# A change to a kernel

A Trainium2 kernel in raw Bass. Each change is traced through the code before it is run; then its result is given, and at the end why.

## The inputs

From the reference program:

~~~python
kernel_name = 'mk_flamingo_gated_d2_seqx_r8_46d15c'
~~~

The reference program's inputs, by name, type and shape:

~~~text
x: float32 [2, 256, 128]
ctx_1024: float32 [2, 512, 128]
mask_1x1xSxS2_bk0: bool [1, 1, 256, 512]
mask_BxSxS2_bk1: bool [2, 256, 512]
g_xattn: float32 [2]
g_ffn: float32 [2]
L0_xattn_Wq: float32 [128, 128]
L0_xattn_bq: float32 [128]
L0_xattn_Wk: float32 [128, 128]
L0_xattn_bk: float32 [128]
L0_xattn_Wv: float32 [128, 128]
L0_xattn_bv: float32 [128]
L0_xattn_Wo: float32 [128, 128]
L0_xattn_bo: float32 [128]
L0_ffn_weight: float32 [128, 128]
L1_xattn_W_Q: float32 [1024, 128]
L1_xattn_b_Q: float32 [1024]
L1_xattn_W_K: float32 [1024, 128]
L1_xattn_b_K: float32 [1024]
L1_xattn_W_V: float32 [1024, 128]
L1_xattn_b_V: float32 [1024]
L1_xattn_W_out: float32 [128, 1024]
L1_xattn_b_out: float32 [128]
L1_ffn_Wg: float32 [128, 32]
L1_ffn_W1: float32 [32, 128, 64]
L1_ffn_W2: float32 [32, 64, 128]
L1_ffn_W3: float32 [32, 128, 64]
L1_ffn_Ws1: float32 [128, 128]
L1_ffn_Ws2: float32 [128, 128]
L1_ffn_Ws3: float32 [128, 128]
~~~

## The kernel

This version passes the check below. Parts that the changes do not touch are left out, as marked.

~~~python
import concourse.bass as bass
from concourse import mybir
from contextlib import ExitStack
F32 = mybir.dt.float32
F32R = mybir.dt.float32r
BF16 = mybir.dt.bfloat16
U8 = mybir.dt.uint8
ALU = mybir.AluOpType
ACT = mybir.ActivationFunctionType
X = mybir.AxisListType.X
P = 128
B, SQ, SK = 2, 256, 512
TOK = B * SQ
NT = TOK // P
NC = B * SK // P
NQ = SQ // P
NK = SK // P
LN_EPS = 1e-5
COL, NCOLS = {}, 0
for _name, _n in (("bq0", 1), ("bk0", 1), ("bq00", 1), ("bk00", 1), ("bq1", 8), ("bk1", 8), ("gates", 4), ("lo_k", 1), ("lo_q", 1),
                  ("neg_half", 4), ("bv0", 1), ("bv1", 8)):
    COL[_name], NCOLS = slice(NCOLS, NCOLS + _n), NCOLS + _n
FAR = 1.7e38
EXPERTS, HID, TOP = 32, 64, 4
CAP = 4 * TOK * TOP // EXPERTS
PAIRS = EXPERTS // 2
HALVES = PAIRS + 1
LEAD = 6
NS, NP, NCOL = 3, 6, 8
NV = 4
NV1 = 3
NKQ = 3
class Block:
    def __init__(self, m, layer, b, g, first):
        self.m, self.layer, self.b, self.g, self.first = m, layer, b, g, first
        self.heads, self.width, self.depth = ((4, 32, 8), (2, 64, 64))[layer]
        self.groups = (4, 8)[layer]
        self.units = self.heads * NQ
        self.end = first + self.units
        last = layer == 1 and b == B - 1 and g == self.groups - 1
        self.mix_at = self.end + (1 if last else (2, 3)[layer])
        late = layer == 1 and b == B - 1 and g >= self.groups - 2
        self.copy_at = self.mix_at + (2 if layer == 1 and not late else 1)
        self.out_at = self.copy_at + (0 if last else 1)
def make_blocks():
    blocks, first = [], 0
    for layer in range(2):
        for b in range(B):
            for g in range((4, 8)[layer]):
                blocks.append(Block(len(blocks), layer, b, g, first))
                first = blocks[-1].end
    return blocks
BLOCKS = make_blocks()
TOTAL = BLOCKS[-1].end
EXPERTS_AT = TOTAL - 1
QUADS = PAIRS // 2
STEPS = QUADS + 1
LN01_AT = 6
L1_AT = BLOCKS[8].first
Y_DONE = {(k.layer, k.b): k.out_at + 1 for k in BLOCKS if k.g == k.groups - 1}
LATE_JOBS = {"ln": 7, "logits": 8, "rank": 11, "turn_gate": 14}
LATE_ROUTER = {3: (0, 1), 5: (3,), 9: (6, 10), 11: (11, 12)}
HIDDEN_AT = {e: (e,) for e in range(2 * STEPS)}
HIDDEN_AT.update({STEPS: (), STEPS + 1: (STEPS, STEPS + 1)})
JOB_BANKS = 4
TWO_BANKS_AT = 60
def make_plan():
    before = [("k", 0), ("ln", 0, 0), ("kn", 0), ("q", 0), ("qn", 0)]
    plan = {1: [("v0", 0)]}
    for k in BLOCKS[8:]:
        plan.setdefault(k.first - (14 if k.m == 9 else 12 if k.m == 10 else 13 if k.g or k.b else 15), []).append(("k", k.m))
        plan.setdefault(k.first - (12 if k.m == 8 else 11), []).append(("q", k.m))
    for n, name in enumerate(("kn", "qn", "v0")):
        plan.setdefault(LN01_AT + (7, 9, 15)[n], []).append((name, 1))
    for two in range(8):
        for half in range(2):
            plan.setdefault(BLOCKS[8 + 2 * two].first - 4 + 4 * half, []).append(("v1", two, half))
# ... lines 78 to 82 left out
        for o, job in ((1, ("turn_x", b)), (3, ("rotate", b)), (7, ("turn_xq", b)), (9, ("ffn", b)),
                       (14, ("ln", 2, b))):
            plan.setdefault(Y_DONE[0, b] + o, []).append(job)
    after = {}
# ... lines 87 to 110 left out
    after = {o: tuple(js) for o, js in after.items()}
    return before, plan, after, number, place, highs
BEFORE, PLAN, AFTER, NUMBER, PLACE, HIGHS = make_plan()
SECOND_BANK = next(j for j in PLACE if PLACE[j] == (1, 1))
MORE_ON_ACT = (36, 40, 42, 46, 48, 68, 70, 78, 80, 102, 110, 112)
GATE_SLOTS = 4
RING = 3
LAG = 3
WEIGHTS_AT = dict(zip((88, 90, 92, 94, 96, 98, 106, 107, 109, 110, 112, 113, 115, 116, 118, 119, 122, 123, 124, 125, 126, 127), range(22)))
WEIGHTS_LATER = {0: (22,), 1: (23, 24), 2: (25, 26)}
def on_act(u):
    return u % 2 == 1 or u in MORE_ON_ACT
SPLIT_AT = dict(zip((23, 33, 42, 49, 54, 58, 62, 66, 70, 74, 77, 80),
                    [("ctx", 0), ("ctx", 1)] + [("w1", g) for g in range(8)] + [("ctx", 2), ("ctx", 3)]))
EXPERT_PIECES = (slice(0, 6), slice(6, 12), slice(12, HALVES))
PIECES_FROM = 14
MASKS_AT = (16, 26, 35, 41)
VALUES_AT = {4: (0, (0, 1, 2, 3)), 28: (1, (0, 1)), 37: (1, (2, 3))}
def mixes(k):
    return k.b + 1 if k.layer == 0 else k.m - 5
def turns_of_stack0(m):
    return m // 4 + (1 if m % 4 else 0)
def turns_of_stack(m):
    return (m - 8) // NKQ + 1
def turn_home(u):
    return u % 3 if u < L1_AT else u % 2
def score_home(u):
    return u % 3 if u < L1_AT else (u + 1) % 2
def maxed_before(u):
    return max((v + 1 for v in range(u) if score_home(v) == score_home(u)), default=0)
def copies_before(i, u):
    return (u - i + 2) // 3
def unit(u):
    k = [k for k in BLOCKS if k.first <= u < k.end][0]
    return (k, *divmod(u - k.first, NQ))
def build(nc, a, out):
    ctx = ExitStack()
    with ctx:
        def sb(name, shape, dt=F32):
            return ctx.enter_context(nc.sbuf_tensor(name, shape, dt))
        def sem(name):
            return ctx.enter_context(nc.semaphore(name))
        bank = [ctx.enter_context(nc.psum_tensor(f"bank{i}", [P, 512], F32)) for i in range(8)]
# ... lines 154 to 158 left out
        u_bank, v_bank, moe_bank = (bank[0], bank[2]), (bank[1], bank[3], bank[5]), (bank[4], bank[7])
        ident = sb("ident", [P, P])
# ... lines 161 to 167 left out
        tanh_g = sb("tanh_g", [P, 4])
        warm = sb("warm", [P, 1])
        x_sb = sb("x_sb", [P, NT, P])
# ... lines 171 to 178 left out
        tmp = sb("tmp", [P, NQ, P])
# ... lines 180 to 246 left out
        def w1_part(n, g):
            return (w1_early if g < 4 else w1_late)[:, g % 4, n, :, :]
        def w1_values(n, g):
            return (w1_early if g < 4 else w1_late)[:, g % 4:g % 4 + 2, n, 2, :]
# ... lines 251 to 256 left out
        yT = tmp[:, :, :].rearrange("p t c -> p (t c)")
# ... lines 258 to 262 left out
        def expert_step(low, which, d):
            if d < QUADS:
                return homes[3 * d + which][:, 256 * low:256 * low + 256]
            c = 256 * (which % 2) + 128 * low
            return homes[3 * d + which // 2][:, c:c + 128]
        def expert_part(low, which, p):
            d, i = divmod(p, 2)
            return expert_step(low, which, d)[:, i * P:(i + 1) * P]
# ... lines 271 to 309 left out
        y_used = sem("y_used")
# ... lines 311 to 315 left out
        late_sc_ready = sem("late_sc_ready")
        sel_ready = sem("sel_ready")
        wgt_ready = sem("wgt_ready")
        gate_staged = sem("gate_staged")
        gate_loaded = [sem(f"gate_loaded{i}") for i in range(GATE_SLOTS)]
        u_ready = sem("u_ready")
        v_ready = sem("v_ready")
        silu_ready = sem("silu_ready")
        prod_ready = sem("prod_ready")
        hid_ready = sem("hid_ready")
        high_hid_ready = sem("high_hid_ready")
        low_hid_ready = sem("low_hid_ready")
        last_low_ready = sem("last_low_ready")
        weights_split = sem("weights_split")
        yT_ready = sem("yT_ready")
        y_turned = sem("y_turned")
        down_done = sem("down_done")
        stored = sem("stored")
        BY_DVE, BY_POOL = ((0, 0), (3, 1)), ((0, 1), (2, 0), (2, 1), (3, 0))
        LN = {(0, 0): 0, (0, 1): 1, (1, 0): 2, (2, 0): 3, (1, 1): 4, (2, 1): 5, (3, 0): 6, (3, 1): 7}
        def ln_tiles(n, b):
            return range(NQ * b, NQ * b + NQ)
        def normed_rows(n, b):
            return (xn_ready, NQ * (BY_DVE.index((n, b)) + 1)) if (n, b) in BY_DVE else (xn_by_pool, NQ * (BY_POOL.index((n, b)) + 1))
        def gated(e):
            return e + 1 - (e + 1) // STEPS
        def jobs_done(groups):
            return 1 + max(n for j, n in NUMBER.items() if (j[0] in ("k", "q") and j[1] - 16 in groups)
                           or (j[0] == "v1" and 2 * j[1] - 8 in groups))
        def freed(job):
            return job_free[PLACE[job][0]], PLACE[job][1] + 1
        staged_k = nc.dram_tensor("staged_k", (B, P, 2, SK), F32R, kind="Internal").ap()
        staged_gate = nc.dram_tensor("staged_gate", (B, PAIRS, 2, SQ), F32, kind="Internal").ap()
        staged_q = nc.dram_tensor("staged_q", (B, P, 4, SQ), F32R, kind="Internal").ap()
        block = ctx.enter_context(nc.Block())
        @block.sync
        def _(sp):
            sp.dma_start(x_sb[:, 0:NQ, :], a["x"][:, 0:NQ, :]).then_inc(ld["x0"], 16)
            sp.dma_start(ctxT[:, 0:SK], a["ctxT"][:, 0:SK]).then_inc(ld["ctx0"], 16)
            sp.dma_start(w0T[:, 0:2, :], a["w0T"][:, 0:2, :]).then_inc(ld["w0"], 16)
            sp.dma_start(fw[:, :], a["L0_ffn_weight"]).then_inc(ld["fw"], 16)
            sp.dma_start(m0_u8[:, :, :], a["mask0"]).then_inc(ld["m0"], 16)
            sp.dma_start(w0T[:, 2:4, :], a["w0T"][:, 2:4, :]).then_inc(ld["w0v"], 16)
            sp.dma_start(x_sb[:, NQ:NT, :], a["x"][:, NQ:NT, :]).then_inc(ld["x1"], 16)
            sp.dma_start(ctxT[:, SK:2 * SK], a["ctxT"][:, SK:2 * SK]).then_inc(ld["ctx1"], 16)
            sp.dma_start(bo0[:, :], a["L0_xattn_bo"].partition_broadcast(P)).then_inc(ld["bo0"], 16)
            sp.dma_start(had[:, :], a["hadamard"]).then_inc(ld["had"], 16)
            def stage_k0(b):
                sp.wait_ge(*freed(("kn", b)))
                for low, src in ((0, k1_high[:, b, :]), (1, k1_low[:, b, :])):
                    sp.dma_start(staged_k[b, :, low, :].bitcast(F32), src.bitcast(F32)).then_inc(k_staged[b], 16)
            def stage_q0(b):
                sp.wait_ge(*freed(("qn", b)))
                for low in range(2):
                    sp.dma_start(staged_q[b, :, low::2, :].bitcast(F32),
                                 q1_split[:, b, low, :].bitcast(F32).unsqueeze(1).to_broadcast([P, 2, SQ])).then_inc(q_staged[b], 16)
            def stack_k0(k):
                i, c = k.m % 4, 32 * k.g
                sp.wait_ge(k_staged[k.b], 32)
                if k.m >= 4:
                    sp.wait_ge(scored, BLOCKS[k.m - 4].end)
                sp.dma_start(k0[:, i, :].bitcast(F32),
                             staged_k[k.b, c:c + 32, :, :].bitcast(F32).rearrange("c j k -> (c j) k").unsqueeze(1)
                             .to_broadcast([64, 2, SK])).then_inc(stacked0[i], 16)
            def stack_q0(k):
                i, c = k.m % 4, 32 * k.g
                sp.wait_ge(q_staged[k.b], 32)
                if k.m >= 4:
                    sp.wait_ge(scored, BLOCKS[k.m - 4].end)
                for h in range(4):
                    sp.dma_start(q0[32 * h:32 * h + 32, i, h, :].bitcast(F32),
                                 staged_q[k.b, c + 8 * h:c + 8 * h + 8, :, :].bitcast(F32)
                                 .rearrange("c j q -> (c j) q")).then_inc(stacked0[i], 16)
# ... lines 389 to 405 left out
            def stack_k(k):
                i, s = k.m % 2, k.m % NKQ
                sp.wait_ge(*freed(("k", k.m)))
                sp.wait_ge(scored, BLOCKS[k.m - NKQ].end)
                for h in range(2):
                    sp.dma_start(k1_both[own[h], s, h, :].bitcast(F32), k1_low[own[h], i, :].bitcast(F32)).then_inc(k_stacked[s][h], 16)
                    sp.dma_start(k1_both[own[1 - h], s, h, :].bitcast(F32), k1_high[own[h], s, :].bitcast(F32)).then_inc(k_stacked[s][h], 16)
            def stack_q(k):
                i, s = k.m % 2, k.m % NKQ
                sp.wait_ge(high_ready, HIGHS["q", k.m])
                sp.wait_ge(scored, BLOCKS[k.m - NKQ].end)
                for h in range(2):
                    sp.dma_start(q1[own[h], s, h, :, :].bitcast(F32),
                                 q1_split[own[h], i, 0, :].bitcast(F32).unsqueeze(1).to_broadcast([64, 2, SQ])).then_inc(q_stacked[s][h], 16)
                    if h == 0:
                        sp.wait_ge(*freed(("q", k.m)))
                    sp.dma_start(q1_both[own[1 - h], s, h, :].bitcast(F32),
                                 q1_split[own[h], i, 1, :].bitcast(F32)).then_inc(q_stacked[s][h], 16)
# ... lines 424 to 429 left out
                            w, name, part = (we1, we3, we2)[n % 3], ("we1", "we3", "we2")[n % 3], EXPERT_PIECES[n // 3]
                            sp.wait_ge(job_done, NUMBER["out", B - 1] + 1)
                            sp.wait_ge(ctx_split, 2 * B)
                            sp.wait_ge(w1_split, 8)
                            sp.wait_ge(mask_ready[1], B * NQ)
                            sp.dma_start(w[:, part, :], a[name][:, part, :]).then_inc(ld[f"moe{n // 3}"], 16)
            def load_gates(b, d):
                n = b * QUADS + d
                if n >= GATE_SLOTS:
                    b_old, d_old = divmod(n - GATE_SLOTS, QUADS)
                    sp.wait_ge(hid_ready, b_old * STEPS + d_old + 1)
                for h in range(2):
                    sp.dma_start(gate_rows[n % GATE_SLOTS][own[h], :].rearrange("p (i t) -> p i t", i=2),
                                 staged_gate[b, 2 * d:2 * d + 2, h, :].partition_broadcast(HID)).then_inc(gate_loaded[n % GATE_SLOTS], 16)
            def store(b):
                sp.wait_ge(y_used, 3 + b)
                sp.dma_start(out.rearrange("b (t p) d -> p b t d", p=P)[:, b, :, :],
                             x_sb[:, NQ * b:NQ * b + NQ, :]).then_inc(stored, 16)
            sp.wait_ge(job_done, jobs_done(range(8)))
            for b in range(B):
                sp.wait_ge(*freed(("turn_gate", b)))
                sp.dma_start(staged_gate[b].rearrange("p h t -> (p h) t"), gateT[b]).then_inc(gate_staged, 16)
                sp.wait_ge(gate_staged, 16 * (b + 1))
                for d in range(QUADS):
                    load_gates(b, d)
            for b in range(B):
                store(b)
            sp.wait_ge(stored, 16 * B)
        @block.gpsimd
        def _(pool):
            late = [0]
            def publish_late(ins):
                late[0] += 1
                ins.then_inc(late_ready, 1)
                pool.wait_ge(late_ready, late[0])
            def power_of(n, b):
                pool.wait_ge(var_ready, LN[n, b] + 1)
                ts = ln_tiles(n, b)
                cols = slice(ts[0], ts[-1] + 1)
                pool.tensor_tensor(rstd[:, cols], veps[:, cols], neg_half[:, cols], ALU.pow).then_inc(rstd_ready, 1)
            def rows_of(n, b):
                if (n, b) in BY_POOL:
                    pool.wait_ge(rstd_ready, LN[n, b] + 1)
                    for i in ln_tiles(n, b):
                        pool.tensor_scalar(xn[:, i, :], x_sb[:, i, :], mv[:, i, 0:1], rstd[:, i:i + 1],
                                           ALU.subtract, ALU.mult).then_inc(xn_by_pool, 1)
            def rstd_of(n, b):
                power_of(n, b)
                rows_of(n, b)
            def norm(u):
                pool.wait_ge(recipped, u + 1)
                p = probs[:, u % NP, :]
                pool.tensor_scalar(p, p, rsum[:, u % NCOL:u % NCOL + 1], 1.0, ALU.mult, ALU.mult).then_inc(normed, 1)
            splits = [0]
            def split(high, low, full, ready):
                splits[0] += 1
                pool.tensor_scalar(high, full, 1.0, 1.0, ALU.mult, ALU.mult).then_inc(split_step, 1)
                pool.wait_ge(split_step, splits[0])
                pool.tensor_tensor(low, full, high.bitcast(F32), ALU.subtract).then_inc(ready, 1)
            def split_part(what, n):
                if what == "ctx":
                    if n % 2 == 0:
                        pool.wait_ge(ld[f"ctx{n // 2}"], 16)
                    c = slice(n * SQ, (n + 1) * SQ)
                    split(ctx_high[:, c], ctx_low[:, c], ctxT[:, c], ctx_split)
                else:
                    pool.wait_ge(ld["w1"], 16)
                    if n == 4:
                        pool.wait_ge(scored, TOTAL // 2)
                    split(w1_part(0, n), w1_part(1, n), w1_full[:, n, :, :], w1_split)
# ... lines 500 to 514 left out
            def low_hid(e):
                if e >= 2 * STEPS - 2:
                    return
                cols = 2 * SQ if e % STEPS < QUADS else SQ
                pool.wait_ge(high_hid_ready, e + 1)
                if e >= RING:
                    pool.wait_ge(down_done, e + 1 - RING)
                pool.tensor_tensor(hid_low[:, e % RING, 0:cols], hidT[:, e % RING, 0:cols], hid_high[:, e % RING, 0:cols].bitcast(F32),
                                   ALU.subtract).then_inc(low_hid_ready, 1)
# ... lines 524 to 530 left out
            pool.wait_ge(ld["m0"], 16)
            pool.tensor_scalar(mask0[:, :, :], m0_u8[:, :, :], FAR, -FAR, ALU.mult, ALU.add).then_inc(mask_ready[0], 1)
            publish_late(pool.memset(q0[:, 2:4, :, :].bitcast(F32), 0.0))
            publish_late(pool.memset(val[:, 1:NV, :, :], 0.0))
            def values(b, g):
                if b:
                    pool.wait_ge(mixed, g + 1)
                pool.wait_ge(*freed(("v0", b)))
                cols_of = [x[:, :, :].rearrange("p k (h j c) -> p k h j c", h=4, j=4)[:, :, :, g, :] for x in (val[:, g, :, :], v_flat)]
                pool.tensor_scalar(cols_of[0], cols_of[1], 1.0, 1.0, ALU.mult, ALU.mult).then_inc(val_ready, 1)
            def scale_bias(layer):
                pool.wait_ge(tanh_ready, 1)
                pool.wait_ge(*((ld["bo1"], 32) if layer else (ld["bo0"], 16)))
                bo = (bo0, bo1)[layer]
                pool.tensor_scalar(bo[:, :], bo[:, :], tanh_g[:, layer:layer + 1], 1.0, ALU.mult, ALU.mult).then_inc(bias_scaled, 1)
            def add_bias(layer, b):
                pool.wait_ge(bias_scaled, layer + 1)
                pool.wait_ge(*normed_rows(2 * layer, b))
                x = x_sb[:, NQ * b:NQ * b + NQ, :]
                pool.tensor_tensor(x, x, (bo0, bo1)[layer][:, :].unsqueeze(1).to_broadcast([P, NQ, P]), ALU.add).then_inc(biased, 1)
            for t in range(-LEAD, TOTAL):
                for b in range(B):
# ... lines 553 to 600 left out
        def _(act):
# ... lines 602 to 604 left out
            def exp(u):
                act.wait_ge(maxed, u + 1)
                if u >= NP:
                    act.wait_ge(turned, u - NP + 1)
                if u >= NCOL:
                    act.wait_ge(recipped, u - NCOL + 1)
                c = u % NCOL
                act.activation(probs[:, u % NP, :], masked[:, u % NS, :], ACT.Exp, scale=-1.0,
                               bias=neg_max[:, c:c + 1], accum_out=sums[:, c:c + 1]).then_inc(exped, 1)
            def copy_turned(u):
                k, h, qt = unit(u)
                act.wait_ge(turned, u + 1)
                if k.m >= 2:
                    act.wait_ge(mixed, k.m - 1)
                i = turn_home(u)
                act.activation(probsT[:, k.m % 2, h, :, qt * P:qt * P + P],
                               (turn_bank if k.layer else turn_bank0)[i][:, :].rearrange("p (k q) -> p k q", q=P),
                               ACT.Copy).then_inc((copied if k.layer else copied0)[i], 1)
            def mix_copy(k):
                n = mixes(k)
                act.wait_ge(mixed, k.m + 1)
                if n in (3, 4):
                    act.wait_ge(job_done, NUMBER["out", n - 3] + 1)
                elif n > 4:
                    act.wait_ge(projected_out, n - 4)
                bias = bv1[:, k.g:k.g + 1] if k.layer else bv0[:, 0:1]
                act.activation(mixT[:, n % 2, :], mix_bank[:, 0:SQ], ACT.Identity, bias=bias).then_inc(mix_copied, 1)
            def job(j):
                name, n = j[0], NUMBER[j]
                if name in ("v0", "v1", "ffn", "rank", "rotate", "out") or j == ("ln", 0, 0):
# ... lines 635 to 663 left out
                elif name == "ln":
                    ts = ln_tiles(*j[1:])
                    c = slice(ts[0] * P, (ts[-1] + 1) * P)
                    if j[1] == 2:
                        act.activation(x1_high[:, c], job_bank[:, 0:SQ], ACT.Copy).then_inc(x1_high_ready, 1)
                    elif j[1] == 3:
                        act.activation(xnT[:, 0, c], job_bank[:, 0:SQ], ACT.Copy).then_inc(half_done, 1)
                        act.activation(x1_high[:, c], job_bank[:, 0:SQ], ACT.Copy).then_inc(x1_high_ready, 1)
                    else:
                        act.activation(xnT[:, j[1] % 3, c], job_bank[:, 0:SQ], ACT.Copy).then_inc(free, 1)
                elif name == "turn_x":
                    act.activation(xnT[:, 1, j[1] * SQ:(j[1] + 1) * SQ], job_bank[:, 0:SQ], ACT.Copy).then_inc(free, 1)
                elif name == "turn_fw":
                    act.activation(fwT[:, :], job_bank[:, 0:P], ACT.Copy).then_inc(free, 1)
                elif name == "turn_xq":
                    act.activation(xqT[:, :], job_bank[:, 0:SQ], ACT.Copy).then_inc(free, 1)
                elif name == "logits":
                    if j[1]:
# ... lines 682 to 693 left out
                elif name == "turn_gate":
                    act.activation(gateT[j[1]], job_bank[0:EXPERTS, 0:SQ], ACT.Copy).then_inc(free, 1)
            act.wait_ge(warm_ready, 1)
            act.activation(warm[:, :], warm[:, :], ACT.Exp)
            act.wait_ge(ld["cols"], 16)
            for j in BEFORE:
                job(j)
            act.activation(tanh_g[:, :], gates[:, :], ACT.Tanh).then_inc(tanh_ready, 1)
            def attend(t):
                for k in BLOCKS:
                    if t == k.copy_at and (k.layer or k.g == 3):
                        mix_copy(k)
                for j in PLAN.get(t - 1, ()):
                    job(j)
                if 0 <= t + LEAD - 2 < TOTAL:
                    exp(t + LEAD - 2)
                if 0 <= t - 1 < TOTAL and on_act(t - 1):
                    copy_turned(t - 1)
            for t in range(-LEAD, EXPERTS_AT):
                attend(t)
                if t == EXPERTS_AT - 1:
                    act.activation(warm[:, :], warm[:, :], ACT.Silu)
            def high_hid(e):
                cols = 2 * SQ if e % STEPS < QUADS else SQ
                act.wait_ge(hid_ready, e + 1)
                if e >= RING:
                    act.wait_ge(down_done, e + 1 - RING)
                act.activation(hid_high[:, e % RING, 0:cols], hidT[:, e % RING, 0:cols], ACT.Copy).then_inc(high_hid_ready, 1)
            def copy_y(b):
                act.wait_ge(down_done, (b + 1) * STEPS)
                if b:
                    act.wait_ge(y_turned, b)
                act.activation(yT, moe_bank[b][:, 0:SQ], ACT.Copy).then_inc(yT_ready, 1)
            for b in range(B):
                for p in range(HALVES):
                    e, n = b * STEPS + p // 2, b * HALVES + p
                    if b == 0 and p % 2 == 0:
                        attend(EXPERTS_AT + p)
                        attend(EXPERTS_AT + p + 1)
                    if p % 2 == 0:
                        wide = 2 * SQ if p < PAIRS else SQ
                        act.wait_ge(u_ready, e + 1)
                        if e >= 2:
                            act.wait_ge(hid_ready, e - 1)
                        act.activation(silu[:, e % 2, 0:wide], u_bank[e % 2][:, 0:wide], ACT.Silu).then_inc(silu_ready, 1)
                        if n + 1 == LATE_JOBS["ln"]:
                            job(("ln", 3, 1))
                        if n == LATE_JOBS["logits"] + 2:
                            job(("logits", 1))
                        if n == LATE_JOBS["turn_gate"] - 2:
                            job(("turn_gate", 1))
                        for done in HIDDEN_AT.get(e - 1, ()):
                            high_hid(done)
                    if n == HALVES + 7:
                        copy_y(0)
            high_hid(2 * STEPS - 1)
            copy_y(1)
        @block.vector
        def _(dve):
            steps = [0]
            def step(ins):
                steps[0] += 1
                ins.then_inc(dve_step, 1)
                dve.wait_ge(dve_step, steps[0])
            def steps_of(instructions):
                for ins in instructions:
                    steps[0] += 1
                    ins.then_inc(dve_step, 1)
                dve.wait_ge(dve_step, steps[0])
            def ln_stats(n, b):
                ts = ln_tiles(n, b)
                steps_of([dve.bn_stats(stats[:, t, :], x_sb[:, t, :]) for t in ts])
                steps_of([dve.bn_aggr(mv[:, t, :], stats[:, t, :]) for t in ts])
                cols = slice(ts[0], ts[-1] + 1)
                dve.tensor_scalar(veps[:, cols], mv[:, cols, 1], LN_EPS, None, ALU.add).then_inc(var_ready, 1)
            def ln_norm(n, b):
                dve.wait_ge(rstd_ready, LN[n, b] + 1)
                for t in ln_tiles(n, b):
                    dve.tensor_scalar(xn[:, t, :], x_sb[:, t, :], mv[:, t, 0:1], rstd[:, t:t + 1],
                                      ALU.subtract, ALU.mult).then_inc(xn_ready, 1)
            def add_y(layer, b, gate):
                x = x_sb[:, NQ * b:NQ * b + NQ, :]
                y = (job_banks[PLACE["out", b][0]][:, 0:SQ] if layer == 0 else moe_bank[0][:, 0:SQ] if layer == 2
                     else y_bank[:, b * SQ:b * SQ + SQ]).rearrange("p (t c) -> p t c", c=P)
                used, n = freed(("out", b)) if layer == 0 else (y_used, 2 * layer + b - 1)
                if layer < 2:
                    dve.wait_ge(biased, (1, 2, 3, 4)[2 * layer + b])
                dve.scalar_tensor_tensor(out=x, in0=y, scalar=tanh_g[:, gate:gate + 1], in1=x,
                                         op0=ALU.mult, op1=ALU.add).then_inc(used, 1)
                dve.wait_ge(used, n)
            def mask_max(u):
                k, h, qt = unit(u)
                dve.wait_ge(scored, u + 1)
                if u >= NS:
                    dve.wait_ge(exped, u - NS + 1)
                mask = mask0[:, qt, :] if k.layer == 0 else mask1[:, k.b, qt, :]
                c = u % NCOL
                dve.tensor_tensor_reduce(out=masked[:, u % NS, :], in0=score_bank[score_home(u)][:, :], in1=mask,
                                         scale=-float(k.depth) ** -0.5, scalar=3.0e38, op0=ALU.add, op1=ALU.min,
                                         accum_out=neg_max[:, c:c + 1]).then_inc(maxed, 1)
            def recip(u):
                c = u % NCOL
                dve.wait_ge(exped, u + 1)
                if u >= NCOL:
                    dve.wait_ge(normed, u - NCOL + 1)
                dve.reciprocal(rsum[:, c:c + 1], sums[:, c:c + 1]).then_inc(recipped, 1)
            def copy_turned(u):
                k, h, qt = unit(u)
                dve.wait_ge(turned, u + 1)
                if k.m >= 2:
                    dve.wait_ge(mixed, k.m - 1)
                i = turn_home(u)
                dve.tensor_copy(probsT[:, k.m % 2, h, :, qt * P:qt * P + P],
                                (turn_bank if k.layer else turn_bank0)[i][:, :]
                                .rearrange("p (k q) -> p k q", q=P)).then_inc((copied if k.layer else copied0)[i], 1)
            def job(j):
                name, n = j[0], NUMBER[j]
                job_bank, free = job_banks[PLACE[j][0]], job_free[PLACE[j][0]]
                if name == "v0":
                    dve.wait_ge(job_done, n + 1)
                    if j[1]:
                        dve.wait_ge(val_ready, 4)
                    dve.tensor_copy(v_flat, job_bank[:, :].rearrange("p (k c) -> p k c", k=NK)).then_inc(free, 1)
                elif name in ("kn", "qn"):
                    dve.wait_ge(high_ready, HIGHS[j])
                    if name == "kn":
                        low, bank_in, bias, high = k1_low[:, j[1], :], job_bank[:, :], bk0, k1_high[:, j[1], :]
                    else:
                        low, bank_in, bias, high = q1_split[:, j[1], 1, :], job_bank[:, 0:SQ], bq0, q1_split[:, j[1], 0, :]
                    dve.scalar_tensor_tensor(out=low, in0=bank_in, scalar=bias[:, 0:1], in1=high.bitcast(F32),
                                             op0=ALU.add, op1=ALU.subtract).then_inc(free, 1)
                elif name == "v1":
                    two, half = j[1:]
                    dve.wait_ge(job_done, n + 1)
                    if two >= 1:
                        dve.wait_ge(mixed, 8 if two < NV1 else 8 + 2 * (two - NV1 + 1))
                    dve.tensor_copy(val1[:, two % NV1, 2 * half:2 * half + 2, :],
                                    job_bank[:, :].rearrange("p (k c) -> p k c", k=2)).then_inc(free, 1)
                elif name == "ln" and j[1] >= 2:
                    dve.wait_ge(x1_high_ready, 2 * (j[1] - 2) + j[2] + 1)
                    c = slice(j[2] * SQ, (j[2] + 1) * SQ)
                    dve.tensor_tensor(x1_low[:, c], job_bank[:, 0:SQ], x1_high[:, c].bitcast(F32), ALU.subtract).then_inc(free, 1)
                elif name in ("k", "q"):
                    k = BLOCKS[j[1]]
                    i, row = k.m % 2, slice(k.g, k.g + 1)
                    if k.layer == 0:
                        dve.wait_ge(high_ready, HIGHS[j])
                        if name == "k":
                            dve.scalar_tensor_tensor(out=k0[:, 0, :], in0=job_bank[:, :], scalar=bk00[:, 0:1], in1=high_k.bitcast(F32),
                                                     op0=ALU.add, op1=ALU.add).then_inc(free, 1)
                            return
                        return
                    dve.wait_ge(high_ready, HIGHS[j])
                    if name == "k":
                        if k.m < 10:
                            dve.wait_ge(k_staged[k.m - 8], 32)
                        else:
                            for h in range(2):
                                dve.wait_ge(k_stacked[(k.m - 2) % NKQ][h], 32 * turns_of_stack(k.m - 2))
                        low, bank_in, bias, high = k1_low[:, i, :], job_bank[:, :], bk1, k1_high[:, k.m % NKQ, :]
                    else:
                        if k.m < 10:
                            dve.wait_ge(q_staged[k.m - 8], 32)
                        else:
                            for h in range(2):
                                dve.wait_ge(q_stacked[(k.m - 2) % NKQ][h], 32 * turns_of_stack(k.m - 2))
                        low, bank_in, bias, high = q1_split[:, i, 1, :], job_bank[:, 0:SQ], bq1, q1_split[:, i, 0, :]
                    dve.scalar_tensor_tensor(out=low, in0=bank_in, scalar=bias[:, row], in1=high.bitcast(F32),
                                             op0=ALU.add, op1=ALU.subtract).then_inc(free, 1)
            def first_rows():
                j = ("ln", 0, 0)
                dve.wait_ge(job_done, NUMBER[j] + 1)
                dve.tensor_copy(xnT[:, 0, 0:SQ], job_banks[PLACE[j][0]][:, 0:SQ]).then_inc(job_free[PLACE[j][0]], 1)
            def query0(h):
                i, r = PLACE["q", 0][0], slice(32 * h, 32 * h + 32)
                ins = dve.scalar_tensor_tensor(out=q0[r, 0, h, :], in0=job_banks[i][r, 0:SQ], scalar=bq00[r, 0:1],
                                               in1=high_q[r, :].bitcast(F32), op0=ALU.add, op1=ALU.add)
                ins.then_inc(q0_ready if h < 3 else job_free[i], 1)
# ... lines 872 to 957 left out
            def router(b, o):
# ... lines 959 to 990 left out
                if o == (12 if b else 14):
# ... lines 992 to 996 left out
                    dve.scalar_tensor_tensor(out=kept[:, :, :], in0=rank, scalar=float(CAP),
                                             in1=sel_b[:, NQ * b:NQ * b + NQ, :],
                                             op0=ALU.is_lt, op1=ALU.mult).then_inc(free, 1)
                    dve.wait_ge(*freed(("rank", b)))
                    if b:
                        dve.wait_ge(late_sc_ready, 1)
# ... lines 1003 to 1044 left out
            def multiply(e):
                if e % STEPS == QUADS:
                    return
                v = v_bank[e % 3][:, :]
                dve.wait_ge(silu_ready, e + 1)
                dve.wait_ge(v_ready, e + 1)
                dve.tensor_tensor(v, v, silu[:, e % 2, :], ALU.mult).then_inc(prod_ready, 1)
# ... lines 1052 to 1064 left out
            for b in range(B):
                for p in range(HALVES):
# ... lines 1067 to 1073 left out
                        multiply(e)
                        for done in HIDDEN_AT[e]:
                            hidden(done)
                    if b == 0:
                        t = EXPERTS_AT + p
                        if 0 <= t - 1 < TOTAL and not on_act(t - 1):
                            copy_turned(t - 1)
                    if n == HALVES + 9:
                        dve.wait_ge(y_turned, 1)
                        add_y(2, 0, 3)
            for e, cols in ((2 * STEPS - 2, 2 * SQ), (2 * STEPS - 1, SQ)):
                dve.wait_ge(high_hid_ready, e + 1)
                dve.wait_ge(down_done, e + 1 - RING)
                dve.tensor_tensor(hid_low[:, e % RING, 0:cols], hidT[:, e % RING, 0:cols], hid_high[:, e % RING, 0:cols].bitcast(F32),
                                  ALU.subtract).then_inc(last_low_ready, 1)
            dve.wait_ge(y_turned, 2)
            add_y(2, 1, 3)
        @block.tensor
        def _(pe):
            def turn_tiles(dst, tiles, rows=P):
                for t, src in enumerate(tiles):
                    ins = pe.transpose(dst[0:rows, t * P:t * P + P], src, ident[:, :])
                return ins
            def three(dst, high, low, moving_high, moving_low):
                pe.matmul(dst, high, moving_high, start=True, stop=False)
                pe.matmul(dst, high, moving_low, start=False, stop=False)
                return pe.matmul(dst, low, moving_high, start=False, stop=True)
            def job(j):
                name, (i, before) = j[0], PLACE[j]
                job_bank = job_banks[i]
                if before:
                    pe.wait_ge(job_free[i], before)
                if j == SECOND_BANK:
                    pe.wait_ge(maxed, L1_AT - 1)
                if name in ("k", "q"):
                    k = BLOCKS[j[1]]
                    if k.layer == 1:
                        pe.wait_ge(w1_split, k.g + 1)
                        high, low = (w1_part(n, k.g)[:, 0 if name == "q" else 1, :] for n in range(2))
                        if name == "q":
# ... lines 1114 to 1116 left out
                            pe.matmul(job_bank[:, 0:SQ], high, x1_high[:, c], start=False, stop=False)
                            pe.wait_ge(*freed(("ln", 2, k.b)))
                            ins = pe.matmul(job_bank[:, 0:SQ], high, x1_low[:, c], start=False, stop=True)
                        else:
# ... lines 1121 to 1126 left out
                    if name == "q":
                        pe.wait_ge(*freed(("ln", 0, 0)))
                        ins = pe.matmul(job_bank[:, 0:SQ], w00T[:, 0, :], xnT[:, 0, 0:SQ], start=True, stop=True)
                    else:
# ... lines 1131 to 1136 left out
                elif name == "qn":
                    pe.wait_ge(*freed(("ln", 0, j[1])))
                    ins = pe.matmul(job_bank[:, 0:SQ], w0T[:, 0, :], xnT[:, 0, j[1] * SQ:j[1] * SQ + SQ], start=True, stop=True)
                elif name == "v0":
# ... lines 1141 to 1161 left out
                elif name == "turn_x":
                    pe.wait_ge(*freed(("out", j[1])))
                    ins = turn_tiles(job_bank, [x_sb[:, t, :] for t in ln_tiles(1, j[1])])
                elif name == "rotate":
                    pe.wait_ge(ld["had"], 16)
                    pe.wait_ge(*freed(("turn_x", j[1])))
                    b = j[1]
                    for t in range(NQ):
# ... lines 1170 to 1177 left out
                elif name == "ffn":
                    pe.wait_ge(*freed(("turn_fw",)))
                    pe.wait_ge(*freed(("turn_xq", j[1])))
                    for t in range(NQ):
                        ins = pe.matmul(job_bank[:, t * P:t * P + P], xqT[:, t * P:t * P + P], fwT[:, :], start=True, stop=True)
                elif name == "logits":
                    pe.wait_ge(ld["wg"], 16)
                    pe.wait_ge(half_done, 2 * j[1] + 1)
                    if j[1]:
                        pe.wait_ge(y_used, 2)
                    for t in range(NQ):
                        c = j[1] * SQ + t * P
# ... lines 1190 to 1228 left out
            def turn(u):
                pe.wait_ge(normed, u + 1)
                i = turn_home(u)
                if u < L1_AT:
                    if u >= 3:
                        pe.wait_ge(copied0[i], u // 3)
                elif u < L1_AT + 2:
                    pe.wait_ge(copied0[i], copies_before(i, L1_AT))
                else:
                    pe.wait_ge(copied[i], (u - L1_AT) // 2)
                turn_tiles((turn_bank0 if u < L1_AT else turn_bank)[i], [probs[:, u % NP, n * P:n * P + P] for n in range(NK)]).then_inc(turned, 1)
# ... lines 1240 to 1264 left out
            def project_out(k):
                n = mixes(k)
                pe.wait_ge(mix_copied, n)
                if k.g == 0:
                    pe.wait_ge(ld["bo1"], 32)
                    if k.b:
                        pe.wait_ge(y_used, 1)
                    else:
                        pe.wait_ge(copied0[2], copies_before(2, L1_AT))
# ... lines 1274 to 1279 left out
            def keep_busy(n):
                for _ in range(n):
                    pe.matmul(mix_bank[:, 0:SQ], val[:, 0, 0, :], val[:, 0, 0:2, :], start=True, stop=True)
            pe.wait_ge(late_ready, 1)
            keep_busy(4)
            for j in BEFORE:
                if j[0] == "ln":
                    pe.wait_ge(ld["ident"], 16)
                job(j)
                keep_busy({"q": 1, "qn": 1}.get(j[0], 0))
# ... lines 1290 to 1311 left out
            def up(e, which, out, ready):
                b, d = divmod(e, STEPS)
                c = slice(b * SQ, b * SQ + SQ)
                if b == 0:
                    pe.wait_ge(weights_split, 3 * d + which + 1)
                if which == 0 and e >= 2:
                    pe.wait_ge(silu_ready, e - 1)
                if which == 1 and e >= 3:
                    pe.wait_ge(hid_ready, e - 2)
                for i, p in enumerate(range(2 * d, min(2 * d + 2, HALVES))):
                    ins = three(out[e % len(out)][:, i * SQ:(i + 1) * SQ], expert_part(0, which, p), expert_part(1, which, p),
                                x1_high[:, c], x1_low[:, c])
                ins.then_inc(ready, 1)
            def down(e, part):
                b, d = divmod(e, STEPS)
                if part != "low":
                    if e == 0:
                        pe.wait_ge(mix_copied, mixes(BLOCKS[-1]))
                    if d == 0 and b:
                        pe.wait_ge(wgt_ready, 2)
                    if b == 0:
                        pe.wait_ge(weights_split, 3 * d + 3)
                    pe.wait_ge(high_hid_ready, e + 1)
                if part != "high":
                    pe.wait_ge(*((low_hid_ready, e + 1) if e < 2 * STEPS - 2 else (last_low_ready, e + 3 - 2 * STEPS)))
                y = moe_bank[b][:, 0:SQ]
                for i, p in enumerate(range(2 * d, min(2 * d + 2, HALVES))):
                    high, low = (hid[:, e % RING, i * SQ:(i + 1) * SQ] for hid in (hid_high, hid_low))
                    w_high, w_low = expert_part(0, 2, p), expert_part(1, 2, p)
                    if part != "low":
                        pe.matmul(y, w_high, high, start=(p == 0), stop=False, skip_group_check=True)
                        pe.matmul(y, w_low, high, start=False, stop=False, skip_group_check=True)
                    if part != "high":
                        ins = pe.matmul(y, w_high, low, start=False, stop=(p == PAIRS), skip_group_check=True)
                if part != "high":
                    ins.then_inc(down_done, 1)
            def turn_y(b):
                pe.wait_ge(yT_ready, b + 1)
                if b:
                    pe.wait_ge(y_used, 3)
                turn_tiles(moe_bank[0], [tmp[:, t, :] for t in range(NQ)]).then_inc(y_turned, 1)
            for b in range(B):
                for p in range(HALVES):
                    e, n = b * STEPS + p // 2, b * HALVES + p
                    if b == 0:
                        attend(EXPERTS_AT + p)
                    if n == 0:
                        pe.wait_ge(maxed, TOTAL)
                        pe.wait_ge(*freed(("ln", 3, 0)))
                    if n == 2:
                        pe.wait_ge(copied[0], (TOTAL - L1_AT) // 2)
                    if n == 3:
                        pe.wait_ge(copied[1], (TOTAL - L1_AT) // 2)
                    if p % 2 == 0:
                        up(e, 0, u_bank, u_ready)
                    if n == HALVES:
                        down(QUADS - LAG, "both")
                    if p % 2 or p == PAIRS:
                        up(e, 1, v_bank, v_ready)
                        for done in HIDDEN_AT.get(e - LAG, ()):
                            if done != QUADS - LAG:
                                down(done, "both")
                    if n == HALVES + 9:
                        turn_y(0)
                    for j in AFTER.get(n, ()):
                        if j == ("ln", 3, 1):
                            pe.wait_ge(*freed(("logits", 0)))
                        job(j)
            for e in range(2 * STEPS - LAG, 2 * STEPS - 2):
                down(e, "both")
            for part in ("high", "low"):
                for e in range(2 * STEPS - 2, 2 * STEPS):
                    down(e, part)
            turn_y(1)
def lay_out(inputs, np):
    f = {n: np.asarray(v) for n, v in inputs.items()}
    new = {}
    new["x"] = f["x"].reshape(NT, P, P).transpose(1, 0, 2)
    new["ctxT"] = f["ctx_1024"].reshape(B * SK, P).T
    new["mask0"] = f["mask_1x1xSxS2_bk0"].reshape(NQ, P, SK).transpose(1, 0, 2)
    new["mask1"] = f["mask_BxSxS2_bk1"].reshape(B, NQ, P, SK).transpose(2, 0, 1, 3)
    w00T = np.empty((P, 2, P), np.float32)
    for i, n in enumerate(("L0_xattn_Wq", "L0_xattn_Wk")):
# ... lines 1395 to 1434 left out
def kernel(**inputs):
# ... lines 1436 to 1441 left out
    def give(name, array):
        arrays[f"in_{name}"] = array
        args[name] = nc.dram_tensor(f"in_{name}", array.shape, _mybir.dt.from_np(array.dtype), kind="ExternalInput").ap()
    for name, array in lay_out(inputs, _np).items():
        give(name, _np.ascontiguousarray(array))
    out = nc.dram_tensor("out_0", (2, 256, 128), _mybir.dt.float32, kind="ExternalOutput").ap()
# ... lines 1448 to 1451 left out
~~~

## The check

Each version is built for the chip and then run in the instruction-level simulator with its race detector on. The run must end, and the outputs must be finite and agree with the reference within bounds. A version can fail by a data race, a semaphore race, a deadlock, NaN or inf, wrong values, a read of memory that it has not written, or a refusal by the build. The simulator fills memory that was never written with NaN and refuses most reads of bytes that still belong to an earlier tile.

## Change 1, to the kernel above

~~~diff
--- before.py
+++ after.py
@@ -58,8 +58,8 @@
 LN01_AT = 6
 L1_AT = BLOCKS[8].first
 Y_DONE = {(k.layer, k.b): k.out_at + 1 for k in BLOCKS if k.g == k.groups - 1}
-LATE_JOBS = {"ln": 7, "logits": 8, "rank": 11, "turn_gate": 14}
-LATE_ROUTER = {3: (0, 1), 5: (3,), 9: (6, 10), 11: (11, 12)}
+LATE_JOBS = {"ln": 8, "logits": 9, "rank": 11, "turn_gate": 14}
+LATE_ROUTER = {3: (0, 1), 5: (3,), 10: (6, 10), 11: (11, 12)}
 HIDDEN_AT = {e: (e,) for e in range(2 * STEPS)}
 HIDDEN_AT.update({STEPS: (), STEPS + 1: (STEPS, STEPS + 1)})
 JOB_BANKS = 4
@@ -442,9 +442,13 @@
                     sp.dma_start(gate_rows[n % GATE_SLOTS][own[h], :].rearrange("p (i t) -> p i t", i=2),
                                  staged_gate[b, 2 * d:2 * d + 2, h, :].partition_broadcast(HID)).then_inc(gate_loaded[n % GATE_SLOTS], 16)
             def store(b):
-                sp.wait_ge(y_used, 3 + b)
-                sp.dma_start(out.rearrange("b (t p) d -> p b t d", p=P)[:, b, :, :],
-                             x_sb[:, NQ * b:NQ * b + NQ, :]).then_inc(stored, 16)
+                if b == 0:
+                    sp.wait_ge(y_used, 3)
+                    sp.dma_start(out.rearrange("b (t p) d -> p b t d", p=P)[:, b, :, :],
+                                 x_sb[:, NQ * b:NQ * b + NQ, :]).then_inc(stored, 16)
+                else:
+                    sp.wait_ge(y_used, 4)
+                    sp.dma_start(out[b, 0:P, :], x_sb[:, NQ * b, :]).then_inc(stored, 16)
             sp.wait_ge(job_done, jobs_done(range(8)))
             for b in range(B):
                 sp.wait_ge(*freed(("turn_gate", b)))
@@ -454,7 +458,7 @@
                     load_gates(b, d)
             for b in range(B):
                 store(b)
-            sp.wait_ge(stored, 16 * B)
+            sp.wait_ge(stored, 16 * (B + 1))
         @block.gpsimd
         def _(pool):
             late = [0]
@@ -723,7 +727,11 @@
                 act.wait_ge(down_done, (b + 1) * STEPS)
                 if b:
                     act.wait_ge(y_turned, b)
-                act.activation(yT, moe_bank[b][:, 0:SQ], ACT.Copy).then_inc(yT_ready, 1)
+                if b == 0:
+                    act.activation(yT, moe_bank[b][:, 0:SQ], ACT.Copy).then_inc(yT_ready, 1)
+                else:
+                    for t in range(NQ):
+                        act.activation(yT[:, t * P:t * P + P], moe_bank[b][:, t * P:t * P + P], ACT.Copy).then_inc(yT_ready, 1)
             for b in range(B):
                 for p in range(HALVES):
                     e, n = b * STEPS + p // 2, b * HALVES + p
@@ -736,9 +744,9 @@
                         if e >= 2:
                             act.wait_ge(hid_ready, e - 1)
                         act.activation(silu[:, e % 2, 0:wide], u_bank[e % 2][:, 0:wide], ACT.Silu).then_inc(silu_ready, 1)
-                        if n + 1 == LATE_JOBS["ln"]:
+                        if n == LATE_JOBS["ln"]:
                             job(("ln", 3, 1))
-                        if n == LATE_JOBS["logits"] + 2:
+                        if n == LATE_JOBS["logits"] + 1:
                             job(("logits", 1))
                         if n == LATE_JOBS["turn_gate"] - 2:
                             job(("turn_gate", 1))
@@ -748,6 +756,8 @@
                         copy_y(0)
             high_hid(2 * STEPS - 1)
             copy_y(1)
+            act.wait_ge(y_used, 5)
+            act.dma_start(out[1, P:SQ, :], x_sb[:, NQ + 1, :]).then_inc(stored, 16)
         @block.vector
         def _(dve):
             steps = [0]
@@ -1086,8 +1096,11 @@
                 dve.wait_ge(down_done, e + 1 - RING)
                 dve.tensor_tensor(hid_low[:, e % RING, 0:cols], hidT[:, e % RING, 0:cols], hid_high[:, e % RING, 0:cols].bitcast(F32),
                                   ALU.subtract).then_inc(last_low_ready, 1)
-            dve.wait_ge(y_turned, 2)
-            add_y(2, 1, 3)
+            for t in range(NQ):
+                x = x_sb[:, NQ + t, :]
+                dve.wait_ge(y_turned, 2 + t)
+                dve.scalar_tensor_tensor(out=x, in0=moe_bank[t][:, 0:P], scalar=tanh_g[:, 3:4], in1=x,
+                                         op0=ALU.mult, op1=ALU.add).then_inc(y_used, 1)
         @block.tensor
         def _(pe):
             def turn_tiles(dst, tiles, rows=P):
@@ -1349,7 +1362,12 @@
                 pe.wait_ge(yT_ready, b + 1)
                 if b:
                     pe.wait_ge(y_used, 3)
-                turn_tiles(moe_bank[0], [tmp[:, t, :] for t in range(NQ)]).then_inc(y_turned, 1)
+                if b == 0:
+                    turn_tiles(moe_bank[0], [tmp[:, t, :] for t in range(NQ)]).then_inc(y_turned, 1)
+                else:
+                    for t in range(NQ):
+                        pe.wait_ge(yT_ready, 2 + t)
+                        pe.transpose(moe_bank[t][:, 0:P], tmp[:, t, :], ident[:, :]).then_inc(y_turned, 1)
             for b in range(B):
                 for p in range(HALVES):
                     e, n = b * STEPS + p // 2, b * HALVES + p
@@ -1366,6 +1384,9 @@
                         up(e, 0, u_bank, u_ready)
                     if n == HALVES:
                         down(QUADS - LAG, "both")
+                    if n == LATE_JOBS["ln"]:
+                        pe.wait_ge(*freed(("logits", 0)))
+                        job(("ln", 3, 1))
                     if p % 2 or p == PAIRS:
                         up(e, 1, v_bank, v_ready)
                         for done in HIDDEN_AT.get(e - LAG, ()):
@@ -1374,9 +1395,8 @@
                     if n == HALVES + 9:
                         turn_y(0)
                     for j in AFTER.get(n, ()):
-                        if j == ("ln", 3, 1):
-                            pe.wait_ge(*freed(("logits", 0)))
-                        job(j)
+                        if j != ("ln", 3, 1):
+                            job(j)
             for e in range(2 * STEPS - LAG, 2 * STEPS - 2):
                 down(e, "both")
             for part in ("high", "low"):
~~~

### Trace

1. Hunks in order.
   - Constants: `LATE_JOBS["ln"]` 7→8, `"logits"` 8→9, and `LATE_ROUTER` key 9→10 for steps (6, 10).
   - SP `store`: batch 1 stores only tile NQ*b = 2 into `out[1, 0:128]`, at `y_used` 4.
   - SP tail: waits `stored` 48 instead of 32.
   - ACT `copy_y(1)`: two copies of 128 columns, each raising `yT_ready`.
   - ACT job gates: `n == 8` for ("ln", 3, 1), `n == 10` for ("logits", 1).
   - ACT tail: waits `y_used` 5, then a DMA of x_sb tile 3 to `out[1, 128:256]`.
   - DVE tail: two adds, from `moe_bank[0]` and `moe_bank[1]`.
   - PE `turn_y(1)`: two transposes into different banks.
   - PE loop: ("ln", 3, 1) runs at n = 8 between the two `up` halves and is skipped in the AFTER loop.

2. `yT_ready` values. `copy_y(0)` raises it to 1, then `copy_y(1)` gives 2 (t=0) and 3 (t=1). PE waits `b + 1` = 2, then `2 + t` = 2 and 3. The increments come from ACT, whose queue is strict FIFO, so 2 means the first half is written and 3 means both are. No other printed line raises it. The counts agree.

3. Could PE write `moe_bank[1]` while ACT still reads it? The bank is `bank[7]`, and the Trainium skill's PSUM page says two engines in one bank and quadrant collide even on disjoint columns. The write at t=1 follows `yT_ready` 3, by which time both ACT reads of `bank[7]` have finished. At t=0 PE writes `bank[4]` while ACT may be reading `bank[7]` columns 128..255, so the banks differ. Closed by `pe.wait_ge(yT_ready, 2 + t)`.

4. Is `bank[4]` free at t=0? `add_y(2, 0, 3)` raises `y_used` to 3 after its read, and `pe.wait_ge(y_used, 3)` precedes the transpose. Then DVE reads `moe_bank[0][:, 0:P]` after `y_turned` 2 while PE may write `bank[7]`: different banks. DVE's second read waits for `y_turned` 3. `y_turned` is 1 from `turn_y(0)`, then 2 and 3 from PE, which completes matmuls in order. ACT has no further PSUM access. Closed.

5. SBUF `tmp`. `copy_y(1)` overwrites the tile that `turn_y(0)` read, and `act.wait_ge(y_turned, b)` with b=1 covers this. While PE reads tmp columns 0..127 at t=0, ACT writes columns 128..255: disjoint. The down sums are complete because ACT waits `down_done` 2*STEPS, which includes the last low parts.

6. Values. yT holds channels on partitions and tokens along columns. Transposing tokens 128t..128t+127 gives token rows by 128 channels, added to `x_sb[:, 2 + t, :]` with the `tanh_g[:, 3:4]` scalar. That is what `add_y(2, 1, 3)` computed over both tiles. DVE has one PSUM tensor and one SBUF tensor, with matching shapes [128, 128].

7. Does the removed `dve.wait_ge(used, n)` leave a hazard? The second DVE add touches a different tile and does not read the first result. Nothing printed follows it on DVE. The readers are the DMAs, each with its own wait.

8. `y_used`: layer 1 gives 1 and 2, batch 0 gives 3, and the tail gives 4 and 5. SP waits 4 for tile 2, ACT waits 5 for tile 3; DVE is strict FIFO, so 4 names exactly the first tail add. The DMA of tile 2 overlaps the DVE write of tile 3: disjoint columns. DRAM rows 0..127 and 128..255 are disjoint, and token t*128+p matches the old rearrangement.

9. Is `stored` a shared-semaphore fault? Three DMAs add 16 each, from the SP and ACT queues. The DMA page warns that a wait below the sum can be met by mixed partial increments. The only printed wait is 48, the whole sum, so it is met only when all have landed. DMA from ACT is legal HWDGE.

10. Could the ACT tail deadlock? ACT's DMA waits for DVE's last add, DVE waits for PE, and PE needs only the two ACT copies issued earlier on ACT's queue. SP reaches its final wait after its own store. The chain ends.

11. Late ln, PE side. At n = 8 (p = 8, even, e = 4) PE runs `up(4, 0)`, needing `silu_ready` 3, then waits for ("logits", 0) to be freed and runs the job; afterwards n = 9 runs `up(4, 1)`. On ACT at n = 8, silu(4) needs `u_ready` 5, raised before the ln job, and then `job(("ln", 3, 1))` follows. Does ACT's earlier `attend(EXPERTS_AT + 9)` wait for a later PE attend? That is t = TOTAL + 8; exp and copy are out of range, and the last `copy_at` is TOTAL + 2. Plan entries that late are in partly left-out `make_plan`; none is printed.

12. Logits. PE runs it from AFTER at n = 9, after `up(4, 1)`, waiting `half_done` 3, which ACT raises at n = 8. ACT takes its output at n = 10 after silu(5), needing `u_ready` 6 from PE's n = 10, which follows the logits matmuls. ACT's silu(5) needs `hid_ready` 4, with hidden(3) on DVE at n = 7. No cycle.

13. DVE steps (6, 10) now at n = 10. If PE's logits needs a DVE product of step 6, does DVE reach n = 10? At n = 9 DVE needs `silu_ready` 5 (ACT n = 8, before the ln job) and `v_ready` 5 (PE n = 9, before logits). Both come earlier, so DVE proceeds. ACT's logits work at n = 10 depends on PE's `up(5, 0)`. The rank job stays at n = 11.

14. Is key 10 looked up on even n? The old keys were all odd. The lookup sits in the left-out lines 1067-1073 and its guard cannot be seen, so this is an open risk, not a finding.

15. Job numbering. ln now precedes `up(e, 1)` at n = 8 instead of running in the AFTER list; it remains before logits, so the order ln, logits, rank, turn_gate is kept in the printed lines. AFTER's other entries are left out. `x1_high` columns 256..511, written later than before, are read by `up` only from n = 17.

16. Forecast: every printed chain closes. The riskiest new access is the PE write into `moe_bank[1]` that ACT has just read, closed by `pe.wait_ge(yT_ready, 2 + t)`. The remaining doubt is the unseen lookup of key 10 and the job order in `make_plan`. A pass is expected.

Verdict before the run: it passes the check (chance of passing: 83 in 100).

### Result

The version passed the check. It also gave the right result on a Trainium2 chip.

## Why change 1 passed

A near version failed with a data race:

~~~text
PsumBankConflict: PSUM bank conflict (core 0): Activation READ(bank7) and the earlier DVE READ(bank7) both use PSUM bank 7, partitions 0-31, and nothing orders them: the earlier instruction is DVE instruction #652 and engine Activation is only synchronized with DVE instructions through #651.
Prior Instruction I-3541 : DVE TensorCopy wait:S[down_done]>=18 out=[dt.float32@tmp_set+128:[[256, 128], [1, 128]]] in=[dt.float32@bank7_set+128:[[512, 128], [1, 128]]]  update:S[second_yT_ready]++1
[cut]
~~~

From that version to this one:

~~~diff
--- before.py
+++ after.py
@@ -329,5 +329,4 @@
         weights_split = sem("weights_split")
         yT_ready = sem("yT_ready")
-        second_yT_ready = sem("second_yT_ready")
         y_turned = sem("y_turned")
         down_done = sem("down_done")
@@ -732,5 +731,6 @@
                     act.activation(yT, moe_bank[b][:, 0:SQ], ACT.Copy).then_inc(yT_ready, 1)
                 else:
-                    act.activation(yT[:, 0:P], moe_bank[b][:, 0:P], ACT.Copy).then_inc(yT_ready, 1)
+                    for t in range(NQ):
+                        act.activation(yT[:, t * P:t * P + P], moe_bank[b][:, t * P:t * P + P], ACT.Copy).then_inc(yT_ready, 1)
             for b in range(B):
                 for p in range(HALVES):
@@ -1097,10 +1097,8 @@
                 dve.tensor_tensor(hid_low[:, e % RING, 0:cols], hidT[:, e % RING, 0:cols], hid_high[:, e % RING, 0:cols].bitcast(F32),
                                   ALU.subtract).then_inc(last_low_ready, 1)
-            dve.wait_ge(down_done, 2 * STEPS)
-            dve.tensor_copy(yT[:, P:SQ], moe_bank[1][:, P:SQ]).then_inc(second_yT_ready, 1)
             for t in range(NQ):
                 x = x_sb[:, NQ + t, :]
                 dve.wait_ge(y_turned, 2 + t)
-                dve.scalar_tensor_tensor(out=x, in0=moe_bank[0][:, t * P:t * P + P], scalar=tanh_g[:, 3:4], in1=x,
+                dve.scalar_tensor_tensor(out=x, in0=moe_bank[t][:, 0:P], scalar=tanh_g[:, 3:4], in1=x,
                                          op0=ALU.mult, op1=ALU.add).then_inc(y_used, 1)
         @block.tensor
@@ -1369,7 +1367,6 @@
                 else:
                     for t in range(NQ):
-                        if t:
-                            pe.wait_ge(second_yT_ready, 1)
-                        pe.transpose(moe_bank[0][:, t * P:t * P + P], tmp[:, t, :], ident[:, :]).then_inc(y_turned, 1)
+                        pe.wait_ge(yT_ready, 2 + t)
+                        pe.transpose(moe_bank[t][:, 0:P], tmp[:, t, :], ident[:, :]).then_inc(y_turned, 1)
             for b in range(B):
                 for p in range(HALVES):
~~~

The easiest place to break is the batch 1 tail, where ACT, PE and DVE share `moe_bank`, that is `bank[4]` and `bank[7]`. The rule is on the Trainium skill's PSUM page: two engines in one bank and quadrant at once collide, reads against reads included, even at disjoint columns.

The near version broke it on `bank[7]`. ACT copied `moe_bank[b][:, 0:P]` while DVE copied `moe_bank[1][:, P:SQ]`; both waited for `down_done` 18, ACT also for PE's `y_turned` 1, and nothing ordered the two. The message names that pair: an Activation READ and the DVE TensorCopy that raises `second_yT_ready`.

Here ACT makes both copies in its `for t in range(NQ)` loop, so one queue drains the sums from `bank[7]`. PE's transpose writes it only after `pe.wait_ge(yT_ready, 2 + t)` reaches 3, when both copies are done. DVE reads it after `y_turned` 3.

The near version also put both transposes in `moe_bank[0]`, so PE's second write could likely meet DVE's first add in `bank[4]`. Its run stopped earlier, so that is not run. `moe_bank[t]` in both the PE and DVE lines separates them.

The final store holds because the only printed wait on `stored` is 48, the sum of three DMAs.

The trace in hindsight. The forecast was right. Steps 3 and 4 decided it: ACT is the sole reader of the batch 1 down sums in `bank[7]` until `yT_ready` 3, and the two transposes use different banks.

Step 10 is false in "PE needs only the two ACT copies": `turn_y(1)` also has `pe.wait_ge(y_used, 3)`, raised by DVE's `add_y(2, 0, 3)`. That add stands earlier on DVE's queue than the tail adds, so the chain still ends.

Steps 11 to 15 rested partly on left-out lines of `make_plan`, the router and the jobs. The result settles the doubts about key 10 of `LATE_ROUTER` and about the order of the late jobs for this version.

To carry over. When a PSUM drain or a final add is split into halves, check every pair of engines per bank and not per column, two readers included, and find the wait that orders each pair.
